# A change to a kernel

A Trainium2 kernel in Tile for eight cores. Each change is traced through the code before it is run; then its result is given, and at the end why.

## The inputs

From the reference program:

~~~python
kernel_name = 'mk_conv_preact_d1_conv_nchw128_fff1d3'
_drawn_inputs = setup_float32
def setup_float32(seed: int = 0):
    np.random.seed(seed)
    _w = jnp.asarray
    def _rec_inputs():
        import jax
        import jax.numpy as jnp
        _gk = jax.random.key(0)
        x = -0.0003972 + 0.9999 * jax.random.normal(jax.random.fold_in(_gk, 1), (64, 128, 64, 25), jnp.float32)
        return x
    x = _rec_inputs()
    def _L0_conv_setup():
        import jax, jax.numpy as jnp
        import numpy as np
        N_HEAD = 8
        key = jax.random.key(0)
        ks = jax.random.split(key, 5)
        N, C, T, V = (64, 128, 64, 25)
        x = jax.random.normal(ks[0], (N, C, T, V), dtype=jnp.float32)
        Wa = jax.random.normal(ks[1], (C, C), dtype=jnp.float32) * (1.0 / np.sqrt(C))
        ba = jax.random.normal(ks[2], (C,), dtype=jnp.float32) * 0.01
        Wp = jax.random.normal(ks[3], (C, C), dtype=jnp.float32) * (1.0 / np.sqrt(C))
        bp = jax.random.normal(ks[4], (C,), dtype=jnp.float32) * 0.01
        temp = jnp.ones((N_HEAD, 1), dtype=jnp.float32)
        denom_bias = jnp.zeros((N_HEAD, 1, 1), dtype=jnp.float32)
        return {'x': x, 'Wa': Wa, 'ba': ba, 'Wp': Wp, 'bp': bp, 'temp': temp, 'denom_bias': denom_bias}
    _L0_conv_all = _L0_conv_setup()
    _L0_conv_in = {k: v for k, v in _L0_conv_all.items() if k in ('Wa', 'ba', 'Wp', 'bp', 'temp', 'denom_bias', )}
    del _L0_conv_all
    return {
        "x": x,
        "L0_conv_Wa": _L0_conv_in["Wa"],
        "L0_conv_ba": _L0_conv_in["ba"],
        "L0_conv_Wp": _L0_conv_in["Wp"],
        "L0_conv_bp": _L0_conv_in["bp"],
        "L0_conv_temp": _L0_conv_in["temp"],
        "L0_conv_denom_bias": _L0_conv_in["denom_bias"],
    }
def setup_float32(seed=0):
    import zlib
    import numpy as np
    out = dict(_drawn_inputs(seed))
    spreads = {'L0_conv_temp': (1.0, 0.6), 'L0_conv_denom_bias': (0.0, 2.0)}
    factors = {'L0_conv_Wa': 25.622, 'L0_conv_ba': 200.0, 'L0_conv_Wp': 25.876, 'L0_conv_bp': 8.0}
    for name, (base, spread) in spreads.items():
        noise = np.random.default_rng([zlib.crc32(name.encode()), seed]).standard_normal(out[name].shape)
        drawn = base * np.exp(spread * noise) if base else spread * noise
        out[name] = jnp.asarray(drawn.astype(out[name].dtype))
    for name, factor in factors.items():
        out[name] = (out[name] * factor).astype(out[name].dtype)
    return out
def setup_inputs():
    return {k: jnp.asarray(v).astype(jnp.bfloat16) for k, v in setup_float32(0).items()}
~~~

## The kernel

This version passes the check below.

~~~python
import numpy as np
import ml_dtypes
from concourse import mybir, bass
from concourse.libnrt import PhysicalAddress, get_dma_mask_from_physical, logical_to_physical_core_id
BF = mybir.dt.bfloat16
F32 = mybir.dt.float32
F16 = mybir.dt.float16
A = mybir.AluOpType
AF = mybir.ActivationFunctionType
AX = mybir.AxisListType.X
EPS_DEN = 1e-8
NB = 13
T = 1600
HALF = [(0, 6), (6, 13)]
LO = [0, 768]
LEN = [768, 832]
RING = 4
P = 9.5
XN, W0, W1, T0, TOT1, C1, SM0, SM1, SM2, PR, TOT2, D1, Y0, O0, X0 = (
    1, 4, 1.5, 6, 9.5, 11, 14, 17, 20, 18, 21.5, 23, 25, 26, 30)
def input_shard_spec():
    return {"x": (("core_a", "core_b", "hbm"), None, None, None)}
def blk_tokens(b):
    return (1472, 1600) if b == 12 else (128 * b, 128 * b + 128)
def const_bf16():
    i = np.arange(128)
    eye = np.eye(128)
    tri = (i[:, None] <= i[None, :]).astype(np.float32)
    late = (i[:, None] >= 64).astype(np.float32)
    head = (i[:, None] // 16 == np.arange(8)[None, :]).astype(np.float32)
    cols = [eye, tri, tri * late, np.ones((128, 128)), np.ones((128, 128)) * late, head]
    return np.concatenate(cols, axis=1).astype(ml_dtypes.bfloat16)
def const_carry():
    cm = np.zeros((44, T), np.float32)
    t = np.arange(T)
    for k in range(12):
        cm[k] = cm[32 + k] = t >= 128 * (k + 1)
    return cm.astype(ml_dtypes.bfloat16)
def const_select():
    m = np.zeros((NB + 1, 8, NB, 8, 16), np.float32)
    for b in range(NB):
        for h in range(8):
            m[b, h, b, h] = -1.0
            m[NB, h, b, h] = 1.0
    return m.reshape(112, NB * 128).astype(np.float16)
def const_f32():
    i = np.arange(128)
    eye = np.eye(128)
    avg = (i[:, None] // 4 == i[None, :] // 4) * 0.25
    return np.concatenate([eye, avg, np.ones((128, 128))], axis=1).astype(np.float32)
def kernel(tc, ins, outs):
    nc = tc.nc
    ctx = nc.allow_low_precision(reason="bf16 operands of fp32 accumulations")
    with ctx:
        _kernel(tc, nc, ins, outs)
def _kernel(tc, nc, ins, outs):
    V, S, G, PE = nc.vector, nc.scalar, nc.gpsimd, nc.tensor
    xv = ins["x"].rearrange("n c t v -> n c (t v)")
    ov = outs[0].rearrange("n c t v -> n c (t v)")
    cb_d = nc.inline_tensor(const_bf16(), name="cb_d")
    sel_d = nc.inline_tensor(const_select(), name="sel_d")
    cc_d = nc.inline_tensor(const_carry(), name="cc_d")
    cf_d = nc.inline_tensor(const_f32(), name="cf_d")
    with tc.sbuf_pool(name="const", bufs=1) as cp, \
            tc.sbuf_pool(name="land", bufs=1) as lp, \
            tc.sbuf_pool(name="work", bufs=2) as wp, \
            tc.psum_pool(name="big", bufs=3) as bigp, \
            tc.psum_pool(name="sm", bufs=2) as smp:
        S.preload_act_table_set("natural_log_exp_and_others")
        xs = [cp.tile([128, T], BF, name=f"x{s}") for s in range(8)]
        land = [lp.tile([128, 7, T], BF, name=f"land{k}") for k in range(RING)]
        cb = cp.tile([128, 5 * 128 + 8], BF, name="cb")
        cf = cp.tile([128, 384], F32, name="cf")
        cm = cp.tile([44, T], BF, name="cm")
        sel = cp.tile([112, NB, 128], F16, name="sel")
        wa_n = cp.tile([128, 128], BF, name="wa_n")
        wp_n = cp.tile([128, 128], BF, name="wp_n")
        vec = cp.tile([128, 2], BF, name="vec")
        tmpb = cp.tile([128, 8], BF, name="tmpb")
        nc.sync.dma_start(out=xs[0][:], in_=xv[0])
        nc.scalar.dma_start(out=cf[:], in_=cf_d[:])
        nc.scalar.dma_start(out=cb[:], in_=cb_d[:])
        nc.sync.dma_start(out=wa_n[:], in_=ins["L0_conv_Wa"][:, :])
        nc.sync.dma_start(out=wp_n[:], in_=ins["L0_conv_Wp"][:, :])
        nc.sync.dma_start(out=vec[:, 0:1], in_=ins["L0_conv_ba"][:].unsqueeze(1))
        nc.sync.dma_start(out=vec[:, 1:2], in_=ins["L0_conv_bp"][:].unsqueeze(1))
        nc.sync.dma_start(out=tmpb[:], in_=ins["L0_conv_temp"][:, :].rearrange("h o -> o h").to_broadcast([128, 8]))
        nc.scalar.dma_start(out=cm[:], in_=cc_d[:])
        nc.scalar.dma_start(out=sel[:], in_=sel_d[:].rearrange("k (b c) -> k b c", c=128))
        for s in range(1, 8):
            nc.sync.dma_start(out=xs[s][:], in_=xv[s])
        eye, tri, tri12, ones, ones64 = (cb[:, 128 * k:128 * k + 128] for k in range(5))
        eyef, avgf, onesf = (cf[:, 128 * k:128 * k + 128] for k in range(3))
        waT = cp.tile([128, 128], BF, name="waT")
        wpT = cp.tile([128, 128], BF, name="wpT")
        tb = cp.tile([128, 8], BF, name="tb")
        bias = cp.tile([128, 2], F32, name="bias")
        t0 = smp.tile([128, 1024], BF, name="T", tag="s")
        PE.transpose(t0[:, 0:128], wa_n[:], eye)
        PE.transpose(t0[:, 128:256], wp_n[:], eye)
        V.tensor_copy(out=waT[:], in_=t0[:, 0:128])
        V.tensor_scalar(out=wpT[:], in0=t0[:, 128:256], scalar1=-1.0, scalar2=None, op0=A.mult)
        V.tensor_tensor(out=tb[:], in0=tmpb[:], in1=cb[:, 640:648], op=A.mult)
        V.tensor_copy(out=bias[:, 1:2], in_=vec[:, 1:2])
        s0 = smp.tile([128, 512], F32, name="sm", tag="s")
        PE.matmul(s0[:, 0:1], lhsT=waT[:], rhs=vec[:, 1:2], start=True, stop=True)
        V.tensor_tensor(out=bias[:, 0:1], in0=vec[:, 0:1], in1=s0[:, 0:1], op=A.subtract)
        crs = [cp.tile([44, 128], BF, name=f"cr{k}") for k in range(4)]
        for c in crs:
            V.memset(c[:], 0.0)
        epsb = cp.tile([128, 1], F32, name="epsb")
        V.memset(epsb[:], 1e-5)
        tinyb = cp.tile([128, 1], F32, name="tinyb")
        V.memset(tinyb[:], 1e-18)
        mvs = cp.tile([128, 8, 2], F32, name="mvs")
        rs = cp.tile([128, 2, 8], F32, name="rs")
        qs = [cp.tile([128, NB + 1, 8], F32, name=f"q{k}") for k in range(3)]
        for q in qs:
            V.memset(q[:, NB], 0.0)
        def stats(s):
            st = wp.tile([128, 4, 6], F32, name="st")
            for k in range(4):
                V.bn_stats(out=st[:, k], in_=xs[s][:, 400 * k:400 * k + 400])
            V.bn_aggr(out=mvs[:, s], in_=st[:])
        def finish_stats(a, z):
            n = z - a
            mean, var = mvs[:, a:z, 0], mvs[:, a:z, 1]
            m2 = wp.tile([128, 6], F32, name="m2")
            V.tensor_tensor(out=m2[:, 0:n], in0=mean, in1=mean, op=A.mult)
            V.tensor_tensor(out=var, in0=var, in1=m2[:, 0:n], op=A.add)
            p = smp.tile([128, 512], F32, name="avg", tag="s")
            PE.matmul(p[:, 0:2 * n], lhsT=avgf, rhs=mvs[:, a:z].rearrange("p s k -> p (s k)"), start=True, stop=True)
            g = wp.tile([128, 6, 2], F32, name="g")
            V.tensor_copy(out=g[:, 0:n].rearrange("p s k -> p (s k)"), in_=p[:, 0:2 * n])
            V.tensor_tensor(out=m2[:, 0:n], in0=g[:, 0:n, 0], in1=g[:, 0:n, 0], op=A.mult)
            V.tensor_tensor(out=m2[:, 0:n], in0=g[:, 0:n, 1], in1=m2[:, 0:n], op=A.subtract)
            S.activation(out=m2[:, 0:n], in_=m2[:, 0:n], func=AF.Ln, bias=epsb[:])
            S.activation(out=rs[:, 0, a:z], in_=m2[:, 0:n], func=AF.Exp, scale=-0.5)
            V.tensor_tensor(out=m2[:, 0:n], in0=g[:, 0:n, 0], in1=rs[:, 0, a:z], op=A.mult)
            V.tensor_scalar(out=rs[:, 1, a:z], in0=m2[:, 0:n], scalar1=-1.0, scalar2=bias[:, 1:2],
                            op0=A.mult, op1=A.add)
        def block_sums(stat, cr, p):
            for b in range(12):
                if b < 6:
                    PE.matmul(p[:, 128 * b:128 * b + 128], lhsT=stat[:, b], rhs=tri, start=b % 4 == 0, stop=False,
                              skip_group_check=True)
            for b in range(12):
                PE.matmul(p[:, 1008 + b:1009 + b], lhsT=stat[:, b], rhs=ones[:, 0:1], start=False, stop=False,
                          skip_group_check=True)
            tot = wp.tile([128, 12], F32, name="tot")
            V.tensor_copy(out=tot[:], in_=p[:, 1008:1020])
            sp = p[0:12, 768:896]
            PE.matmul(sp, lhsT=tot[:], rhs=eyef, start=False, stop=False, is_transpose=True, skip_group_check=True)
            V.tensor_copy(out=cr[0:12, :], in_=sp)
            V.tensor_tensor(out=cr[32:44, :], in0=sp, in1=cr[0:12, :], op=A.subtract)
        def second_half(stat):
            p = bigp.tile([128, 1024], F32, name="big")
            for b in range(6, NB):
                c0 = 128 * (b - 6)
                w = 64 if b == 12 else 128
                m = tri12[:, 64:128] if b == 12 else tri
                PE.matmul(p[:, c0:c0 + w], lhsT=stat[:, b], rhs=m, start=c0 % 512 == 0, stop=False,
                          skip_group_check=True)
            return p
        def carry(p, cr, h):
            for c0 in range(0, LEN[h], 512):
                w = min(512, LEN[h] - c0)
                PE.matmul(p[:, c0:c0 + w], lhsT=cr[:], rhs=cm[:, LO[h] + c0:LO[h] + c0 + w],
                          start=False, stop=True, skip_group_check=True)
        SL = [slice(LO[h], LO[h] + LEN[h]) for h in range(2)]
        def all_stats():
            for s in range(8):
                stats(s)
                if s < 2:
                    finish_stats(s, s + 1)
                yield 2.5 * (s + 1)
            finish_stats(2, 8)
        def sample(s):
            xn = wp.tile([128, T], BF, name="xn", bufs=4)
            eng = V if s == 0 else G
            eng.tensor_scalar(out=xn[:], in0=xs[s][:], scalar1=rs[:, 0, s:s + 1], scalar2=rs[:, 1, s:s + 1],
                              op0=A.mult, op1=A.add)
            w = wp.tile([128, T], BF, name="w", bufs=4)
            sq = wp.tile([128, T], BF, name="sq", bufs=3)
            sqT = wp.tile([128, NB, 128], BF, name="sqT")
            for h in range(2):
                yield W0 + h * W1
                p = bigp.tile([128, 1024], F32, name="big")
                for c0 in range(0, LEN[h], 512):
                    n = min(512, LEN[h] - c0)
                    PE.matmul(p[:, c0:c0 + n], lhsT=waT[:], rhs=xn[:, LO[h] + c0:LO[h] + c0 + n], start=True, stop=True)
                S.activation(out=w[:, SL[h]], in_=p[:, 0:LEN[h]], func=AF.Identity, bias=bias[:, 0:1])
                eng = V if s == 0 else G
                eng.tensor_tensor(out=sq[:, SL[h]], in0=w[:, SL[h]], in1=w[:, SL[h]], op=A.mult)
                yield T0 + h * W1
                tp = smp.tile([128, 1024], BF, name="T", tag="s")
                b0, b1 = HALF[h]
                for b in range(b0, b1):
                    a, z = blk_tokens(b)
                    PE.transpose(tp[:, 128 * (b - b0):128 * (b - b0) + 128], sq[:, a:z], eye)
                V.tensor_copy(out=sqT[:, b0:b1], in_=tp[:, 0:128 * (b1 - b0)].rearrange("p (b c) -> p b c", c=128))
            yield TOT1
            cr = crs[2 * (s % 2)]
            p = bigp.tile([128, 1024], F32, name="big")
            block_sums(sqT, cr, p)
            ratio = wp.tile([128, T], BF, name="ratio")
            for h in range(2):
                if h == 1:
                    yield C1
                    p = second_half(sqT)
                carry(p, cr, h)
                l = wp.tile([128, 832], F32, name="l")
                S.activation(out=l[:, 0:LEN[h]], in_=p[:, 0:LEN[h]], func=AF.Ln, bias=tinyb[:])
                S.activation(out=ratio[:, SL[h]], in_=l[:, 0:LEN[h]], func=AF.Exp, scale=-1.0)
                V.tensor_scalar(out=ratio[:, SL[h]], in0=ratio[:, SL[h]], scalar1=1e12, scalar2=None, op0=A.min)
                V.tensor_tensor(out=ratio[:, SL[h]], in0=ratio[:, SL[h]], in1=sq[:, SL[h]], op=A.mult)
            sq1 = wp.tile([128, NB, 128], BF, name="sq1", bufs=3)
            V.tensor_scalar(out=sq1[:], in0=sqT[:], scalar1=1.0, scalar2=None, op0=A.add)
            yield SM0
            p = smp.tile([128, 512], F32, name="sm", tag="s")
            for b in range(NB):
                a, z = blk_tokens(b)
                PE.matmul(p[:, 8 * b:8 * b + 8], lhsT=ratio[:, a:z], rhs=tb[:], start=b == 0, stop=False,
                          skip_group_check=True)
            mx = wp.tile([128, 8], F32, name="mx")
            V.tensor_reduce(out=mx[:], in_=p[:, 0:104].rearrange("p (b h) -> p h b", h=8), axis=AX, op=A.max)
            PE.matmul(p[0:8, 256:384], lhsT=mx[:], rhs=eyef, start=False, stop=False, is_transpose=True,
                      skip_group_check=True)
            m8 = wp.tile([8, 1], F32, name="m8")
            V.tensor_reduce(out=m8[:], in_=p[0:8, 256:384], axis=AX, op=A.max)
            dg = wp.tile([8, 8], F32, name="dg")
            V.tensor_scalar(out=dg[:], in0=eyef[0:8, 0:8], scalar1=m8[:], scalar2=-1.0, op0=A.mult, op1=A.mult)
            PE.matmul(p[:, 0:104].rearrange("p (b h) -> p b h", h=8), lhsT=onesf[0:8, :],
                      rhs=dg[:].unsqueeze(1).to_broadcast([8, NB, 8]), start=False, stop=True, skip_group_check=True)
            q = qs[s % 3]
            e = wp.tile([128, NB, 8], BF, name="e")
            S.activation(out=e[:].rearrange("p b h -> p (b h)"), in_=p[:, 0:104], func=AF.Exp)
            V.tensor_copy(out=q[:, 0:NB].rearrange("p b h -> p (b h)"), in_=p[:, 0:104])
            yield SM1
            p = smp.tile([128, 512], F32, name="C", tag="s")
            c = p[:, 0:112].rearrange("p (b h) -> p b h", h=8)
            PE.matmul(c[:, 0:12], lhsT=tri, rhs=e[:, 0:12], start=True, stop=False, skip_group_check=True)
            PE.matmul(c[:, 12], lhsT=tri12, rhs=e[:, 12], start=False, stop=False, skip_group_check=True)
            PE.matmul(c[:, 13], lhsT=ones64, rhs=e[:, 12], start=False, stop=False, skip_group_check=True)
            for b in range(12):
                PE.matmul(c[:, b + 1:14], lhsT=ones, rhs=e[:, b].unsqueeze(1).to_broadcast([128, 13 - b, 8]),
                          start=False, stop=b == 11, skip_group_check=True)
            ez = wp.tile([128, 8], F32, name="ez")
            V.tensor_scalar(out=ez[:], in0=c[:, 13], scalar1=EPS_DEN, scalar2=None, op0=A.mult)
            d = wp.tile([128, 14, 8], F32, name="d")
            V.tensor_tensor(out=d[:], in0=c, in1=ez[:].unsqueeze(1).to_broadcast([128, 14, 8]), op=A.add)
            S.activation(out=d[:], in_=d[:], func=AF.Ln)
            yield PR
            pr = wp.tile([128, NB, 128], BF, name="pr")
            G.tensor_tensor(out=pr[:].rearrange("p b (h d) -> p (b h) d", d=16),
                            in0=sq1[:].rearrange("p b (h d) -> p (b h) d", d=16),
                            in1=e[:].rearrange("p b h -> p (b h)").unsqueeze(2).to_broadcast([128, 104, 16]), op=A.mult)
            G.tensor_tensor(out=pr[0:1, 0].rearrange("p (h d) -> p h d", d=16),
                            in0=pr[0:1, 0].rearrange("p (h d) -> p h d", d=16),
                            in1=ez[0:1].unsqueeze(2).to_broadcast([1, 8, 16]), op=A.add)
            yield SM2
            V.tensor_tensor(out=q[:], in0=q[:], in1=d[:], op=A.add)
            p = smp.tile([128, 512], F32, name="qt", tag="s")
            PE.transpose(p[0:112, 0:128], q[:].rearrange("p b h -> p (b h)"), eyef)
            qT = wp.tile([112, 128], F16, name="qT")
            V.tensor_scalar(out=qT[:], in0=p[0:112, 0:128], scalar1=-1000.0, scalar2=None, op0=A.max)
            V.memset(q[:, NB], 0.0)
            yield TOT2
            cr = crs[2 * (s % 2) + 1]
            p = bigp.tile([128, 1024], F32, name="big")
            block_sums(pr, cr, p)
            y = wp.tile([128, T], BF, name="y")
            for h in range(2):
                if h == 1:
                    yield D1
                    p = second_half(pr)
                carry(p, cr, h)
                S.activation(out=p[:, 0:LEN[h]], in_=p[:, 0:LEN[h]], func=AF.Ln)
                b0, b1 = HALF[h]
                for b in range(b0, b1):
                    c0 = 128 * (b - b0)
                    n = 64 if b == 12 else 128
                    PE.matmul(p[:, c0:c0 + n], lhsT=sel[:, b], rhs=qT[:, 128 - n:128], start=False, stop=True,
                              skip_group_check=True)
                r = wp.tile([128, 832], BF, name="r2")
                S.activation(out=r[:, 0:LEN[h]], in_=p[:, 0:LEN[h]], func=AF.Exp, scale=-1.0)
                V.tensor_tensor(out=y[:, SL[h]], in0=r[:, 0:LEN[h]], in1=w[:, SL[h]], op=A.mult)
            for h in range(2):
                yield O0 + h * W1
                o = bigp.tile([128, 1024], F32, name="big")
                for c0 in range(0, LEN[h], 512):
                    n = min(512, LEN[h] - c0)
                    a = LO[h] + c0
                    PE.matmul(o[:, c0:c0 + n], lhsT=wpT[:], rhs=y[:, a:a + n], start=True, stop=False)
                    PE.matmul(o[:, c0:c0 + n], lhsT=eye, rhs=xn[:, a:a + n], start=False, stop=True)
                V.scalar_tensor_tensor(out=xs[s][:, SL[h]], in0=o[:, 0:LEN[h]], scalar=0.0, in1=xs[s][:, SL[h]],
                                       op0=A.max, op1=A.add)
        def exchange(cc, s, sem):
            dst_t = land[s % RING]
            for arm in tc.SwitchCoreId([mybir.EngineType.Pool, mybir.EngineType.SP], n=128):
                rank = arm.logical % 8
                base = arm.logical - rank
                phys = [logical_to_physical_core_id(base + r, arm.node_id_4, trn_type="TRN2") for r in range(8)]
                if rank == 0:
                    cc.wait_entry_barrier(synchronizes=[dst_t[:]])
                    nc.sync.dma_start(out=ov[s], in_=xs[s][:])
                    inc = sum(bin(get_dma_mask_from_physical(phys[r], phys[0])).count("1") for r in range(1, 8))
                    cc.wait_inc(sem, inc, acquire=[dst_t[:]])
                    for r in range(1, 8):
                        nc.sync.dma_start(out=ov[8 * r + s], in_=dst_t[:, r - 1])
                else:
                    dst = PhysicalAddress.from_phys(phys[0], node_id=arm.node_id_4)
                    cc.remote_dma(dst_t[:, rank - 1], xs[s][:], remote_sem=sem, pid=dst.pnc, routing_id=dst.rid,
                                  dma_engine_mask=get_dma_mask_from_physical(phys[rank], phys[0]))
        group = [list(range(8))]
        work = [(-1, 0, all_stats())] + [(P * s + XN, s, sample(s)) for s in range(8)]
        def until(time):
            while work and min(w[:2] for w in work) < (time, 0):
                k = min(range(len(work)), key=lambda k: work[k][:2])
                t, s, gen = work[k]
                off = next(gen, None)
                if off is None:
                    del work[k]
                else:
                    work[k] = (P * s + off, s, gen)
        with tc.collective(replica_groups=group, alternate_barrier_sems=True, shared_outs=[t[:] for t in land],
                           sems=RING) as cc:
            for s in range(RING):
                until(P * s + X0)
                exchange(cc, s, cc.sems[s])
        for s in range(RING, 8):
            with tc.collective(replica_groups=group, alternate_barrier_sems=True, shared_outs=[land[s % RING][:]],
                               sems=1) as cc:
                until(P * s + X0)
                exchange(cc, s, cc.sems[0])
~~~

## The check

Each version is built for the chip and then run in the instruction-level simulator with its race detector on. The run must end, and the outputs must be finite and agree with the reference within bounds. A version can fail by a data race, a semaphore race, a deadlock, NaN or inf, wrong values, a read of memory that it has not written, or a refusal by the build. The simulator fills memory that was never written with NaN and refuses most reads of bytes that still belong to an earlier tile. Tile gives a tile its slot at its first write; tiles of one tag take their slots in the order in which the code first writes them, while other ready work may be reordered; a deadlock over slots is found when the kernel is built.

## Change 1, to the kernel above

~~~diff
--- before.py
+++ after.py
@@ -16,8 +16,8 @@
 LEN = [768, 832]
 RING = 4
 P = 9.5
-XN, W0, W1, T0, TOT1, C1, SM0, SM1, SM2, PR, TOT2, D1, Y0, O0, X0 = (
-    1, 4, 1.5, 6, 9.5, 11, 14, 17, 20, 18, 21.5, 23, 25, 26, 30)
+XN, W0, W1, T0, TOT1, C1, SM0, SM1, SM2, PR, TOT2, D1, O0, X0 = (
+    0, 3, 1.5, 7, 11, 12.5, 16.5, 19.5, 23, 22, 27, 28.5, 32, 36)
 def input_shard_spec():
     return {"x": (("core_a", "core_b", "hbm"), None, None, None)}
 def blk_tokens(b):
@@ -176,7 +176,7 @@
                 yield 2.5 * (s + 1)
             finish_stats(2, 8)
         def sample(s):
-            xn = wp.tile([128, T], BF, name="xn", bufs=4)
+            xn = wp.tile([128, T], BF, name="xn", bufs=5)
             eng = V if s == 0 else G
             eng.tensor_scalar(out=xn[:], in0=xs[s][:], scalar1=rs[:, 0, s:s + 1], scalar2=rs[:, 1, s:s + 1],
                               op0=A.mult, op1=A.add)
@@ -214,7 +214,7 @@
                 S.activation(out=ratio[:, SL[h]], in_=l[:, 0:LEN[h]], func=AF.Exp, scale=-1.0)
                 V.tensor_scalar(out=ratio[:, SL[h]], in0=ratio[:, SL[h]], scalar1=1e12, scalar2=None, op0=A.min)
                 V.tensor_tensor(out=ratio[:, SL[h]], in0=ratio[:, SL[h]], in1=sq[:, SL[h]], op=A.mult)
-            sq1 = wp.tile([128, NB, 128], BF, name="sq1", bufs=3)
+            sq1 = wp.tile([128, NB, 128], BF, name="sq1", bufs=2)
             V.tensor_scalar(out=sq1[:], in0=sqT[:], scalar1=1.0, scalar2=None, op0=A.add)
             yield SM0
             p = smp.tile([128, 512], F32, name="sm", tag="s")
~~~

### Trace

1. The diff, hunk by hunk.
 - Constants: `Y0` goes; `XN` falls from 1 to 0, `W0` from 4 to 3; `T0`, `TOT1`, `C1`, `SM0`, `SM1`, `SM2`, `PR`, `TOT2`, `D1`, `O0`, `X0` rise. This alters the code order of every step of `sample`, hence of the first writes in tags `xn`, `w`, `sq`, `sqT`, `sq1`, `big`, `s`, and the order against `all_stats`.
 - `xn` goes from 4 to 5 slots of [128, 1600] bf16.
 - `sq1` goes from 3 to 2 slots of [128, 13, 128] bf16.

2. Names. The tuple holds 14 names, and the values 0, 3, 1.5, 7, 11, 12.5, 16.5, 19.5, 23, 22, 27, 28.5, 32, 36 are also 14. `PR`=22 and `SM2`=23 land on the right names. The yields use `W0`, `T0`, `TOT1`, `C1`, `SM0`, `SM1`, `PR`, `SM2`, `TOT2`, `D1`, `O0`; no printed line reads `Y0`, so its removal breaks no name.

3. Space. One more `xn` slot adds 3200 bytes per partition, and one `sq1` slot fewer frees 13·128·2 = 3328. The pool shrinks by 128 bytes.

4. Is two `sq1` slots too few? The tile is written after `C1` (12.5) and last read at `PR` (22). Sample s+2 writes its own at 12.5 + 19 = 31.5, after 22. Sample 2's write thus follows sample 0's last read in code order, and no slot cycle forms.

5. Do the other tags hold?
 - `w`: written from 3, last read in the 28.5 segment; s+4 writes at 41.
 - `xn`: written at 0, last read at `O0 + W1` = 33.5; s+5 writes at 47.5.
 - `sq`: 3 to 12.5; s+3 writes at 31.5.
 - `sqT`: 7 to 12.5; s+2 writes at 26.
 - `pr`: 22 to 28.5; s+2 writes at 41.
 - `y`: 27 to 33.5; s+2 writes at 46.
 - `q`: three tiles, 16.5 to 23; s+3 writes at 45.

 Every reuse comes later in code than the last read.

6. PSUM. Each `big` tile is two banks, three slots, and each `s` tile is one bank, two slots: 8 banks in all. No PSUM tile is used across a yield: `p` from `block_sums` finishes its Ln before `yield C1` or `yield D1`, after which `second_half` takes a new one. The new times carry no bank across a step.

7. Does each sample still find its statistics? The reader is `eng.tensor_scalar(out=xn[:], in0=xs[s][:], scalar1=rs[:, 0, s:s + 1], scalar2=rs[:, 1, s:s + 1],`, run at time 9.5·s + `XN`. The writers of `rs` are the `S.activation(out=rs[:, 0, a:z]` and `V.tensor_scalar(out=rs[:, 1, a:z]` lines in `finish_stats`. The generator `all_stats` starts at -1, and each resume is at `2.5 * (s + 1)`.
 - Time -1: `stats(0)`, `finish_stats(0, 1)`, writing column 0.
 - Time 2.5: `stats(1)`, `finish_stats(1, 2)`, writing column 1.
 - Times 5, 7.5, 10, 12.5, 15, 17.5: `stats(2)` to `stats(7)`, with no write of `rs`.
 - Time 20: `finish_stats(2, 8)`, writing columns 2 to 7.

8. The readers against those writers. Sample 0 at time 0 follows -1. Sample 1 at 9.5 follows 2.5. Sample 2 runs at 19 + 0 = 19, before 20. Formerly it ran at 19 + 1 = 20, and the key `work[k][:2]` compared (20, 0) with (20, 2), so the statistics came first by the tie. Now (19, 2) is below (20, 0), and `until` takes sample 2 first. The first call is `until(P * s + X0)` with bound 36, so both steps lie inside it.

9. Does anything else write `rs[:, :, 2]` before time 19? The tile is `rs = cp.tile([128, 2, 8], F32, name="rs")` with no memset; unlike `q`, `crs` or `epsb` it has no fill. Columns 2 to 7 come from the one call at time 20. Dependencies follow code order, so the Pool read of column 2 has no producer to wait for, and the later write must instead wait for that read. No schedule can put the write first. The bytes read are never-written memory, filled with NaN; NaN scale and shift would make all of sample 2's `xn` NaN, then `w` and `sq`.

10. Samples 3 to 7 start at 28.5 and later, after 20. The exchange at `X0` = 36 follows 33.5, so `xs[s]` is finished in code before it is sent.

11. Weighing. The slot and PSUM changes hold. One fault is certain on every schedule: the sample 2 normalization reads `rs` columns ahead of their only writer. The NaN downstream is its consequence; the unwritten read is met first. The forecast is a failure by a read of never-written memory.

Verdict before the run: it reads memory that it has not written, or goes out of bounds (chance of passing: 3 in 100).

### Result

The version read memory that it had not written, or went out of bounds.

~~~text
concourse.bass_interp.WorkerFailure: Worker process crashed during simulation: 1 (exit code 1), 2 (exit code 1), 3 (exit code 1), 4 (exit code 1), 5 (exit code 1), 6 (exit code 1), 7 (exit code 1), 8 (exit code 1)
Worker 1 raised RuntimeError: Attempt to read data for sbuf tensor rs_174 (id: 37) accessed memory that's uninitialized
(The other workers' errors are in this exception's `raised`, and on stderr.)
~~~

## Trying a fix

Step 8 found this fault: worker 1's `rs_174` is the `rs` whose column 2 sample 2 reads at 19, before `finish_stats(2, 8)` at 20. All workers share the order. A 2.25 stride puts that call at 18 and keeps `XN` at 0.

~~~diff
--- before.py
+++ after.py
@@ -174,5 +174,5 @@
                 if s < 2:
                     finish_stats(s, s + 1)
-                yield 2.5 * (s + 1)
+                yield 2.25 * (s + 1)
             finish_stats(2, 8)
         def sample(s):
~~~

Columns 2 to 7 of `rs` are now written in code at 18, before sample 2 reads at 19; `stats(1)` at 2.25 still precedes sample 1 at 9.5. No tile size or slot count changes, and the `avg`, `st`, `m2` and `g` tiles never cross a yield that needs their slots. The remaining risk is a second fault in the longer schedule that the first one hid, though every slot reuse recounted follows the last read. A pass is likely. Chance of passing: 93 in 100.

The patched version passed the check.

The pass confirms that the unwritten read is gone and that no second fault showed behind it; the patched version was not run on a chip. The patch cures the fault: the writer at 18 now precedes the reader at 19, with the new offsets and slot counts kept. The later statistics now come a little earlier in code among the samples' work. Finishing sample 2's statistics separately, as for samples 0 and 1, and starting the last call at 3 would by the same rule put the writer first too; that was not run.

## Why change 1 failed

The deciding rule is Tile's: it takes dependencies from the order in which instructions are traced, so a reader traced first cannot wait for a later writer. Before the change only a tie at time 20 protected these lines, settled by the second member of the key. A chip would be harmed too, since sample 2 would be normalized with whatever bytes lay there (not run).

The trace in hindsight. The forecast was right, and by the real cause. Step 8 decided it, on the resume times listed in step 7; step 9 closed the escape by finding no fill of `rs`. The patched version keeps the new times of `sample`, the slot counts and the PSUM use, so its pass bears out steps 2 to 6 and 10 as far as the simulator shows.

To carry over. When a hand-timed schedule of generators gets new offsets, recompute each consumer's key against the key of the step that writes its operands, and look for orders that rested only on a tie.
